# A change to a kernel

A Trainium2 kernel in raw Bass. Each change is traced through the code before it is run; then its result is given, and at the end why.

## The inputs

From the reference program:

~~~python
kernel_name = 'mk_gps_d1_gnn_r8_11a605'
~~~

The reference program's inputs, by name, type and shape:

~~~text
x: float32 [6250, 256]
src: int32 [106250]
dst: int32 [106250]
edge_attr_3: float32 [106250, 3]
L0_gnn_W: float32 [256, 256]
L0_gnn_a_src: float32 [8, 32]
L0_gnn_a_dst: float32 [8, 32]
L0_gnn_edge_W: float32 [256, 3]
L0_gnn_edge_b: float32 [256]
L0_gnn_bias: float32 [256]
L0_mix_W_qkv: float32 [256, 768]
L0_mix_b_qkv: float32 [768]
L0_mix_W_out: float32 [256, 256]
L0_mix_b_out: float32 [256]
L0_ffn_Wr: float32 [256, 8]
L0_ffn_br: float32 [8]
L0_ffn_ln_g: float32 [8, 256]
L0_ffn_ln_b: float32 [8, 256]
L0_ffn_W1: float32 [8, 256, 1024]
L0_ffn_b1: float32 [8, 1024]
L0_ffn_W2: float32 [8, 1024, 256]
L0_ffn_b2: float32 [8, 256]
~~~

## The kernel

This version passes the check below. Parts that the changes do not touch are left out, as marked.

~~~python
from contextlib import ExitStack
import numpy as np
import concourse.bass as bass
from concourse import mybir
F32 = mybir.dt.float32
I32 = mybir.dt.int32
BF16 = mybir.dt.bfloat16
ALU = mybir.AluOpType
ACT = mybir.ActivationFunctionType
AX = mybir.AxisListType
P = 128
N = 6250
C = 256
NT = -(-N // P)
NP = NT * P
LAST = N - (NT - 1) * P
HEADS, HD = 8, 32
E = 106250
EG = -(-E // P)
EP = EG * P
ROW = C + 2 * HEADS
REC = 32
CAP = 36
GS = 4
GMAX = CAP // GS
FRONT = 4
SO = 8
DC = 64
X = 8
FH = 1024
FT = 256
# ... lines 32 to 35 left out
class Chain:
    def __init__(self, eng, sem, per=0):
        self.eng, self.sem, self.per, self.base, self.k = eng, sem, per, 0, 0
    def tile(self, t):
        self.base, self.k = t * self.per, 0
    def end(self):
        assert self.k == self.per, self.k
    def step(self, ins):
        ins.then_inc(self.sem, 1)
# ... lines 45 to 50 stand in the diff
def after(eng, sem, value):
    if not isinstance(value, int) or value > 0:
        eng.wait_ge(sem, value)
def gate(eng, sem, value, passed):
    after(eng, sem, value)
    eng.sem_inc(passed, 1)
# ... lines 57 to 61 left out
def steps(eng, n, step, ring=2):
# ... lines 63 to 70 left out
def bc(ap, axis, n):
    shape = list(ap.shape)
    shape.insert(axis, n)
    return ap.unsqueeze(axis).to_broadcast(shape)
def at_tile(buf, t):
    return buf[:, bass.ds(t, 1), :].rearrange("p a c -> p (a c)")
# ... lines 77 to 83 stand in the diff
    v.wait_ge(mm, 1)
    ch.run(v.tensor_copy(tot, total[:, 0:c]))
    if pad is not None:
        pad(tot)
    ch.run(v.tensor_tensor_scan(off, ones[:, 0:c], tot, 0.0, ALU.mult, ALU.add))
# ... lines 89 to 102 stand in the diff
    ys = nc.dram_tensor("ys", [FMAX * FT, C], F32).ap()
    with ExitStack() as top:
        def sb(name, shape, dt=F32, ctx=top):
            return ctx.enter_context(nc.sbuf_tensor(name, shape, dt))
        def sem(name, ctx=top):
            return ctx.enter_context(nc.semaphore(name))
        def recycled(names, ctx):
            made = [nc.alloc_semaphore(name=name) for name in names]
            def clear():
                nc.clear_and_free_semaphores(made)
                nc.all_engine_barrier()
            ctx.callback(clear)
            return made
        psum = top.enter_context(nc.psum_tensor("psum", [P, 8 * 512], F32))
        bank = [psum[:, 512 * i:512 * i + 512] for i in range(8)]
        ident = sb("ident", [P, P])
        tri = sb("tri", [P, P])
        ones = sb("ones", [P, P])
        iota = sb("iota", [P, P])
        eps = sb("eps", [P, 1])
# ... lines 123 to 129 stand in the diff
        over = sb("over", [P, 1], I32)
        mask = sb("mask", [P, NT, CAP])
        ew = sb("ew", [P, 4, C], BF16)
# ... lines 133 to 136 left out
        passed = sem("passed")
        with ExitStack() as ph:
# ... lines 139 to 152 left out
            cen = sb("cen", [P, 6], ctx=ph)
            erow = sb("erow", [P, C], ctx=ph)
            esel = sb("esel", [P, 3], ctx=ph)
# ... lines 156 to 191 stand in the diff
                                         (bvc[:], bv_in), (wout[:], wout_in.rearrange(rows, p=P)), (bout[:], bout_in),
                                         (gbias[:], gbias_in), (whs[:, :, 0:C], whT_in.rearrange(rows, p=P)),
# ... lines 194 to 225 stand in the diff
                                          start=(o == 0), stop=(o == 1), skip_group_check=True)
                        for o in range(2):
                            pe.matmul(bank[1][:, 0:C], bvrep[:, o, :], wout[:, o, :], start=(o == 0), stop=(o == 1),
                                      skip_group_check=True)
                        for ic in range(2):
                            for o in range(2):
# ... lines 232 to 272 stand in the diff
                        ch.run(v.tensor_scalar(cen[:], cen[:], -1.0 / C, None, ALU.mult))
                        for o in range(2):
                            for a in range(2):
                                ch.step(v.tensor_scalar(wqk[:, o, a, :], wqk[:, o, a, :], cen[:, 2 * o + a:2 * o + a + 1], None, ALU.add))
                            ch.step(v.tensor_scalar(bqk[:, o, :], bqk[:, o, :], cen[:, 4 + o:5 + o], None, ALU.add))
# ... lines 278 to 283 stand in the diff
                        ch.run(v.tensor_copy(epart[:, 2, :], erest[:]))
                        ch.run(v.tensor_scalar(erest[:], epart[:, 0, :], esel[:, 0:1], None, ALU.mult))
# ... lines 286 to 290 left out
                        v.wait_ge(prep_mm, 1)
                        ch.step(v.tensor_copy(wmo[:].rearrange("p o c -> p (o c)"), bank[0][:]))
                        ch.step(v.tensor_copy(whs[:, :, C:ROW], bank[2][:, 0:32].rearrange("p (o c) -> p o c", o=2)))
# ... lines 294 to 335 stand in the diff
                        gi = info[:, :, 0]
                        ch.run(v.tensor_scalar(slots, dmax[:], float(GS + 1), float(CAP), ALU.max, ALU.min))
                        ch.run(v.tensor_scalar(groups, slots, float(GS - 1), None, ALU.add))
# ... lines 339 to 368 left out
                        slot = bc(iota[:, 0:CAP], 1, NT)
                        past = onehot[:, 0:NT * CAP].rearrange("p (t s) -> p t s", t=NT)
                        ch.step(v.tensor_tensor(mask[:], slot, bc(lead, 2, CAP), ALU.is_lt))
# ... lines 372 to 424 stand in the diff
                tab = sb("tab", [P, 2, ROW], ctx=nd)
                qk = sb("qk", [P, 2, 2, C], ctx=nd)
# ... lines 427 to 437 left out
                c_ln, c_post, c_act, c_end = (sem(s, nd) for s in ("c_ln", "c_post", "c_act", "c_end"))
                ld_x, x_ready, var_ready, sd_ready, xn_ready, xt_mm, xt_ready, q_mm, h_mm, m_mm = (
                    sem(s, nd) for s in ("ld_x", "x_ready", "var_ready", "sd_ready", "xn_ready", "xt_mm",
                                         "xt_ready", "q_mm", "h_mm", "m_mm"))
                qk_ready, k2_ready, q4_ready, k2n_ready, k4_ready, g_mm, q2n_ready, m_added = (
                    sem(s, nd) for s in ("qk_ready", "k2_ready", "q4_ready", "k2n_ready", "k4_ready", "g_mm",
                                         "q2n_ready", "m_added"))
                tab_ready, zero_ready, ss_ready, rs_ready, gt_ready, kv_mm = (
                    sem(s, nd) for s in ("tab_ready", "zero_ready", "ss_ready", "rs_ready", "gt_ready", "kv_mm"))
                st_zero = sem("st_zero", nd)
                st_tab = [sem(f"st_tab{i}", nd) for i in range(2)]
                st_q = [sem(f"st_q{i}", nd) for i in range(2)]
                XT, QP, HP, MP, GP, CP = bank[0], bank[1], bank[2], bank[3], bank[4], bank[5]
                with nc.Block() as block:
                    @block.sync
                    def _(sp):
                        v3 = x[0:(NT - 1) * P, :].rearrange("(t p) c -> p t c", p=P)
                        for a in range(4):
                            sp.dma_start(xm[:, 12 * a:12 * a + 12, :], v3[:, 12 * a:12 * a + 12, :]).then_inc(ld_x, 16)
                        sp.wait_ge(x_ready, 1)
                        sp.dma_start(xm[0:LAST, NT - 1, :], x[(NT - 1) * P:N, :]).then_inc(ld_x, 16)
                        sp.wait_ge(zero_ready, 1)
                        sp.dma_start(xs.rearrange("(r p) c -> p r c", p=P), bc(zero[:, 0:C], 1, (FMAX + 2) * FT // P)).then_inc(st_zero, 16)
                        sp.dma_start(ys.rearrange("(r p) c -> p r c", p=P), bc(zero[:, 0:C], 1, FMAX * FT // P)).then_inc(st_zero, 16)
                        def store(t, b):
                            after(sp, tab_ready, t + 1)
                            sp.dma_start(table[bass.ds(t * P, P), :], tab[:, b, :]).then_inc(st_tab[b], 16)
                            after(sp, q2n_ready, t + 1)
                            sp.dma_start(q2d[bass.ds(t * P, P), :], q2r[:, b, :]).then_inc(st_q[b], 16)
# ... lines 467 to 473 left out
                    def _(pe):
# ... lines 475 to 477 left out
                        def project(t, b):
                            after(pe, xn_ready, t + 1)
                            after(pe, xt_ready, t)
                            for o in range(2):
                                mm = pe.transpose(XT[:, P * o:P * o + P], xn[:, b, P * o:P * o + P], ident[:])
                            mm.then_inc(xt_mm, 1)
                            for ps, w, width, free, done in (
# ... lines 485 to 489 left out
                                for o in range(2):
                                    mm = pe.matmul(ps[:, 0:width], xT[:, b, P * o:P * o + P], w[:, o, :],
                                                   start=(o == 0), stop=(o == 1))
                                mm.then_inc(done, 1)
                        def sums(t, b, n):
                            after(pe, k2n_ready, t + 1)
                            after(pe, k4_ready, t + 1)
                            for o in range(2):
# ... lines 498 to 501 left out
                                mm = pe.matmul(CP[:, 2 + o:3 + o], k4[0:n, b, P * o:P * o + P], ones[0:n, 0:1],
                                               start=False, stop=False, skip_group_check=True)
                            mm.then_inc(g_mm, 1)
                        def step(t, b):
                            if not (isinstance(t, int) and t == NT):
                                project(t, b)
                            if not (isinstance(t, int) and t == 0):
                                sums(t - 1, 1 - b, LAST if isinstance(t, int) and t == NT else P)
                        steps(pe, NT + 1, step)
                        pe.wait_ge(gt_ready, 1)
                        for cb in range(2):
                            for o in range(2):
                                mm = pe.matmul(XT[:, C * cb:C * cb + C], gts[:, o, P * cb:P * cb + P], wmo[:, o, :],
# ... lines 515 to 517 left out
                    def _(act):
                        def first(t, b):
# ... lines 520 to 536 left out
                        def step(t, b):
                            if not (isinstance(t, int) and t == NT):
                                first(t, b)
                            if not (isinstance(t, int) and t == 0):
                                squares(t - 1, 1 - b)
# ... lines 542 to 589 left out
                        def step(t, b):
                            if not (isinstance(t, int) and t == NT):
                                first(t, b)
                            if not (isinstance(t, int) and t == 0):
                                second(t - 1, 1 - b)
# ... lines 595 to 609 left out
        with ExitStack() as ed:
# ... lines 611 to 628 left out
            with ExitStack() as eb:
# ... lines 630 to 639 left out
                RT = [bank[4].bitcast(BF16), bank[5].bitcast(BF16)]
                AC = [bank[6], bank[7]]
# ... lines 642 to 653 left out
                    def _(sp):
                        def store(t, b):
                            after(sp, oo_ready, t + 1)
                            sp.dma_start(aggs[bass.ds(t * P, P), :], oo[:, b, :]).then_inc(st_oo[b], 16)
                        steps(sp, NT, store)
                        sp.wait_ge(st_oo[0], 16 * 25)
                        sp.wait_ge(st_oo[1], 16 * 24)
# ... lines 661 to 874 left out
                    def _(sp):
                        def tile(t, j):
                            sp.dma_start(oo[:, 0, :], aggs[bass.ds(t * P, P), :]).then_inc(ld_row, 16)
                            after(sp, row_done, j + 1)
                            sp.dma_start(aggs[bass.ds(t * P, P), :], oo[:, 1, :]).then_inc(st_row, 16)
                            after(sp, st_row, 16 * j + 16)
                            sp.sem_inc(passed, 1)
                        over_tiles(sp, tile)
# ... lines 883 to 916 left out
                    def _(act):
                        def chunk(q):
                            after(act, turned, q + 1)
                            act.copy(recT[:, 0, 0:SG, :].rearrange("p k e -> p (k e)"), RT[0][:, 0:SG * P]).then_inc(rec_ready, 1)
                            after(act, al_ready, q + 1)
                            act.activation(pr[:, 0, 0:(SO + 1) * HEADS], al[:, 0, 0:(SO + 1) * HEADS], ACT.Exp).then_inc(exp_ready, 1)
                        over_tiles(act, lambda t, j: over_chunks(act, t, chunk))
# ... lines 924 to 992 left out
        with ExitStack() as ro:
# ... lines 994 to 1008 left out
            both = sb("both", [P, X * NT], ctx=ro)
# ... lines 1010 to 1027 left out
            QT, MX, UT, LG = bank[0], bank[1], bank[2], bank[3]
            with nc.Block() as block:
                @block.sync
                def _(sp):
                    sp.dma_start(wr[:], wr_in.rearrange("(o p) c -> p o c", p=P)).then_inc(ld_wr, 16)
                    sp.dma_start(br[:], br_in).then_inc(ld_wr, 16)
                    def load(t, b):
                        after(sp, q_mm, t - 1)
                        sp.dma_start(qrow[:, b, :], q2d[bass.ds(t * P, P), :]).then_inc(ld_q[b], 16)
                    steps(sp, NT, load)
# ... lines 1038 to 1078 left out
                    def step(t, b):
                        if not (isinstance(t, int) and t == NT):
                            mix(t, b)
                        if not (isinstance(t, int) and t == 0):
                            router(t - 1, 1 - b)
# ... lines 1084 to 1089 left out
                def _(act):
                    def first(t, b):
# ... lines 1092 to 1102 left out
                    def step(t, b):
                        if not (isinstance(t, int) and t == NT):
                            first(t, b)
                        if not (isinstance(t, int) and t == 0):
                            second(t - 1, 1 - b)
# ... lines 1108 to 1118 left out
                def _(v):
                    ln = Chain(v, c_ln, 6)
                    def first(t, b):
# ... lines 1122 to 1148 left out
                    def step(t, b):
                        if not (isinstance(t, int) and t == NT):
                            first(t, b)
                        if not (isinstance(t, int) and t == 0):
                            second(t - 1, 1 - b)
# ... lines 1154 to 1157 left out
                    top, tmp = small[:, 1, :], small[:, 2, :]
# ... lines 1159 to 1163 left out
                    v.sem_inc(ex_in, 1)
# ... lines 1165 to 1184 left out
                    v.sem_inc(cnt_ready, 1)
                    def pad(tot):
# ... lines 1187 to 1190 left out
                        ch.run(v.tensor_copy(tot, int_a[:]))
                        ch.run(v.tensor_tensor_scan(small[:, 3, 0:X], ones[:, 0:X], tot, 0.0, ALU.mult, ALU.add))
                        ch.run(v.tensor_copy(xinfo[:, X, 0:1], small[:, 3, X - 1:X]))
# ... lines 1194 to 1200 stand in the diff
                        ch.run(v.tensor_reduce(tmp, over(hot[:]), AX.X, ALU.add))
                        ch.run(v.tensor_copy(xplace[:, :, k], tmp))
                    v.sem_inc(place_ready, 1)
        with ExitStack() as ff:
# ... lines 1205 to 1214 left out
            ld_b, ld_xr, x_mm, xt_ready, h_mm, gelu_done, y_mm, y_out, y_stored, st_y, w_used, y_free, y_rows = (
                sem("f_" + s, ff) for s in ("ld_b", "ld_xr", "x_mm", "xt_ready", "h_mm", "gelu_done", "y_mm", "y_out",
                                            "y_stored", "st_y", "w_used", "y_free", "y_rows"))
            ld_w = [sem(f"f_ld_w{i}", ff) for i in range(2)]
            FM = FH // P
            HB = bank[1:5]
# ... lines 1221 to 1223 left out
            with nc.Block() as block:
                @block.sync
                def _(sp):
                    def rows(i):
                        return xs[bass.ds(i * FT, FT), :].rearrange("(r p) c -> p r c", p=P)
                    sp.sem_inc(y_stored, 1)
                    sp.dma_start(xr[:], rows(0)).then_inc(ld_xr, 16)
                    for dst, src in ((fb1[:], b1_in), (fb2[:].rearrange("p e c -> p (e c)"), b2_in), (lng[:], lng_in),
                                     (lnb[:], lnb_in)):
                        sp.dma_start(dst, src).then_inc(ld_b, 16)
# ... lines 1234 to 1236 left out
                    with sp.Fori(0, n) as i:
# ... lines 1238 to 1240 left out
                        sp.dma_start(ys[bass.ds(i * FT, FT), :].rearrange("(r p) c -> p r c", p=P), yo[:]).then_inc(st_y, 16)
                        after(sp, st_y, (i + 1) * 16)
                        sp.sem_inc(y_stored, 1)
# ... lines 1244 to 1246 left out
                def _(pool):
                    for e in range(X):
                        after(pool, w_used, e - 1)
                        pool.dma_start(fw1[:, e % 2, :, :], w1[e].rearrange("(o p) f -> p o f", p=P)).then_inc(ld_w[e % 2], 16)
                        pool.dma_start(fw2[:, e % 2, :, :], w2[e].rearrange("(m p) c -> p m c", p=P)).then_inc(ld_w[e % 2], 16)
                @block.tensor
                def _(pe):
                    def turn(i):
                        after(pe, ld_xr, (i + 1) * 16)
                        for o in range(2):
                            for r in range(2):
                                mm = pe.transpose(bank[0][:, FT * o + P * r:FT * o + P * r + P], xr[:, r, P * o:P * o + P], ident[:])
                        mm.then_inc(x_mm, 1)
                    turn(0)
                    for e in range(X):
                        n, before = tiles_of(pe, e)
                        pe.wait_ge(ld_w[e % 2], 32 * (e // 2 + 1))
                        with pe.Fori(0, n) as c:
                            i = pe.snap(before + c)
                            after(pe, xt_ready, i + 1)
                            for m in range(FM):
                                after(pe, gelu_done, i * FM + m + 1)
                                for o in range(2):
                                    mm = pe.matmul(HB[m % 4][:, 0:FT], fw1[:, e % 2, o, P * m:P * m + P], xT[:, o, :],
# ... lines 1271 to 1273 left out
                            for r in range(2):
                                if r == 0:
                                    after(pe, y_free, i + 1)
                                for m in range(FM):
                                    if r == 0:
                                        after(pe, gelu_done, i * FM + m + 5)
                                    mm = pe.matmul(bank[5 + r][:, 0:C], hT[:, m, P * r:P * r + P], fw2[:, e % 2, m, :],
# ... lines 1281 to 1284 left out
                def _(act):
                    act.sem_inc(gelu_done, 4)
                    act.wait_ge(ld_b, 64)
                    for e in range(X):
                        n, before = tiles_of(act, e)
                        with act.Fori(0, n) as c:
                            i = act.snap(before + c)
                            for m in range(FM):
                                after(act, h_mm, i * FM + m + 1)
                                act.activation(hT[:, m, :], HB[m % 4][:, 0:FT], ACT.Gelu,
                                               bias=fb1[:, FM * e + m:FM * e + m + 1]).then_inc(gelu_done, 1)
                @block.vector
                def _(v):
# ... lines 1298 to 1335 left out
                def _(pool):
                    def fetch(t, b):
                        after(pool, o_ready, t - R + 1)
                        pool.tensor_copy(cidx[:, b, :], at_tile(xplace, t)).then_inc(c_pool, 1)
                        gate(pool, c_pool, t + 1, passed)
                        for k in range(2):
                            pool.indirect_dma_start(yrow[:, b, k, :], None, ys,
                                                    bass.IndirectOffsetOnAxis(ap=cidx[:, b, k:k + 1], axis=0)).then_inc(ld_y[b], 16)
                    steps(pool, NT, fetch, R)
# ... lines 1345 to 1353 left out
                    def step(t, b):
                        after(v, st_o[b], 4 * (t - b))
                        add(t, b)
                    steps(v, NT, step, R)
                @block.sync
                def _(sp):
                    def store(t, b):
                        after(sp, o_ready, t + 1)
                        if isinstance(t, int) and t == NT - 1:
                            sp.dma_start(out[t * P:N, :], orow[0:LAST, b, :]).then_inc(st_o[b], 16)
                        else:
                            sp.dma_start(out[bass.ds(t * P, P), :], orow[:, b, :]).then_inc(st_o[b], 16)
                    steps(sp, NT, store, R)
                    for b in range(R):
                        sp.wait_ge(st_o[b], 16 * (NT // R + (b < NT % R)))
# ... lines 1369 to 1375 left out
        pad = np.full((EP - E,) + v.shape[1:], fill, v.dtype)
# ... lines 1377 to 1413 left out
~~~

## The check

Each version is built for the chip and then run in the instruction-level simulator with its race detector on. The run must end, and the outputs must be finite and agree with the reference within bounds. A version can fail by a data race, a semaphore race, a deadlock, NaN or inf, wrong values, a read of memory that it has not written, or a refusal by the build. The simulator fills memory that was never written with NaN and refuses most reads of bytes that still belong to an earlier tile.

## Change 1, to the kernel above

~~~diff
--- before.py
+++ after.py
@@ -45,6 +45,8 @@
         self.k += 1
     def wait(self):
         self.eng.wait_ge(self.sem, self.base + self.k)
+    def lag(self, n):
+        self.eng.wait_ge(self.sem, self.base + self.k - n)
     def run(self, ins):
         self.step(ins)
         self.wait()
@@ -77,7 +79,7 @@
 def places(v, ch, mm, onehot, scan, small, below, total, ones, classes, pad):
     c = classes
     cnt, tot, off, row = small[:, 0, 0:c], small[:, 4, 0:c], small[:, 5, 0:c], small[:, 6, 0:c]
-    ch.run(v.tensor_tensor_scan(scan[:], ones[:, 0:1].to_broadcast([P, onehot.shape[1]]), onehot[:], 0.0,
+    ch.run(v.tensor_tensor_scan(scan, ones[:, 0:1].to_broadcast([P, onehot.shape[1]]), onehot, 0.0,
                                 ALU.mult, ALU.add))
     ch.run(v.tensor_tensor_scan(row, ones[:, 0:c], cnt, 0.0, ALU.mult, ALU.add))
     ch.run(v.tensor_tensor(row, row, cnt, ALU.subtract))
@@ -89,14 +91,13 @@
     ch.run(v.tensor_tensor(off, off, tot, ALU.subtract))
     ch.run(v.tensor_tensor(off, off, row, ALU.subtract))
     ch.run(v.scalar_tensor_tensor(out=off, in0=below[:, 0:c], scalar=-1.0, in1=off, op0=ALU.add, op1=ALU.add))
-    s3 = scan[:].rearrange("p (c t) -> p c t", c=c)
+    s3 = scan.rearrange("p (c t) -> p c t", c=c)
     ch.run(v.tensor_tensor(s3, s3, bc(off, 2, onehot.shape[1] // c), ALU.add))
 def gps_kernel(nc, x, dst_i, src_i, attr, wqk_in, bqk_in, wvT_in, bv_in, wout_in, bout_in, gbias_in, whT_in,
                wh_in, asd_in, erow_in, wr_in, br_in, lng_in, lnb_in, w1, b1_in, w2, b2_in,
                ident_in, tri_in, sel_in, iota_in, node_in, out):
     table = nc.dram_tensor("table", [NP, ROW], F32).ap()
     recs = nc.dram_tensor("recs", [EP + FRONT, REC], BF16).ap()
-    meta = nc.dram_tensor("meta", [NP, 4], I32).ap()
     q2d = nc.dram_tensor("q2d", [NP, C], F32).ap()
     aggs = nc.dram_tensor("aggs", [NP, C], F32).ap()
     xs = nc.dram_tensor("xs", [(FMAX + 2) * FT, C], F32).ap()
@@ -123,7 +124,7 @@
         xm = sb("xm", [P, NT, C])
         kvo = sb("kvo", [P, 2, C])
         degs = sb("degs", [P, NT])
-        metas = sb("metas", [P, NT, 4], I32)
+        metas = sb("metas", [P, NT, 2], I32)
         place_i = sb("place_i", [P, NT], I32)
         fetch = sb("fetch", [P, NT + 1, 2], I32)
         info = sb("info", [P, NT, 6], I32)
@@ -156,36 +157,62 @@
             epart = sb("epart", [P, 3, C], BF16, ctx=ph)
             erest = sb("erest", [P, C], ctx=ph)
             with ExitStack() as hs:
-                zero_bf = sb("zero_bf", [P, 512], BF16, ctx=hs)
-                iota_bf = sb("iota_bf", [P, P], BF16, ctx=hs)
-                dsti = sb("dsti", [P, EG], I32, ctx=hs)
-                part_i = sb("part_i", [P, EG], I32, ctx=hs)
-                dlo = sb("dlo", [P, EG], ctx=hs)
-                dhi = sb("dhi", [P, EG], ctx=hs)
-                oh_lo = sb("oh_lo", [P, 3, P], BF16, ctx=hs)
-                oh_hi = sb("oh_hi", [P, 3, NT], BF16, ctx=hs)
+                BL = EG // 3
+                RG = EG // 3
+                part = xm[:].rearrange("p t c -> p (t c)")
+                FIT = NT * C // BL
+                rows_a = part.bitcast(I32)[:, 0:FIT * BL].rearrange("p (t s) -> p t s", t=FIT)
+                rows_b = sb("rows_b", [P, NT - FIT, BL], I32, ctx=hs)
+                def node_row(t):
+                    return rows_a[:, t, :] if t < FIT else rows_b[:, t - FIT, :]
+                onehot = part[:, 0:DC * NT]
+                scan = part[:, DC * NT:2 * DC * NT]
+                bndi = sb("bndi", [P, 3], I32, ctx=hs)
+                bndf = sb("bndf", [P, 3], ctx=hs)
+                diag = sb("diag", [P, 3, P], ctx=hs)
+                bnd = sb("bnd", [P, 3 * P], ctx=hs)
+                below = sb("below", [P, 4, 3 * P], ctx=hs)
+                nodes = sb("nodes", [P, NT], I32, ctx=hs)
+                nodef = sb("nodef", [P, NT], ctx=hs)
+                shift = sb("shift", [P, P], ctx=hs)
+                wrap = sb("wrap", [P, P], ctx=hs)
+                wcol = sb("wcol", [P, 2], ctx=hs)
+                blk = sb("blk", [P, NT], ctx=hs)
+                blki = sb("blki", [P, NT], I32, ctx=hs)
+                fine = sb("fine", [P, NT], ctx=hs)
+                first = sb("first", [P, NT + 1], ctx=hs)
                 deg = sb("deg", [P, NT], ctx=hs)
                 small = sb("small", [P, 8, DC], ctx=hs)
-                nodes = sb("nodes", [P, NT], I32, ctx=hs)
-                msrc = sb("msrc", [P, NT, 5], I32, ctx=hs)
-                mstage = sb("mstage", [P, 4, 5], I32, ctx=hs)
+                posi = sb("posi", [P, NT], I32, ctx=hs)
+                poslo = sb("poslo", [P, NT], ctx=hs)
+                poshi = sb("poshi", [P, NT], ctx=hs)
+                hot_hi = sb("hot_hi", [P, NT, NT], ctx=hs)
+                vals = sb("vals", [P, NT, 3, NT], ctx=hs)
                 dmax = sb("dmax", [P, NT], ctx=hs)
-                onehot = sb("onehot", [P, DC * NT], ctx=hs)
-                scan = sb("scan", [P, DC * NT], ctx=hs)
-                (ld_const, ld_w, ld_edge, dve_c, pe_c, act_c, pool_c, prep_ready, prep_mm, oh_lo_ready, oh_hi_ready, oh_used,
-                 hist_done, iota_ready, hi_ready, deg_ready, deg_mm, cnt_ready, cnt_mm, msrc_ready, degs_ready, dmax_ready,
-                 meta_in) = recycled(
-                    ("ld_const", "ld_w", "ld_edge", "t_dve", "t_pe", "t_act", "t_pool", "prep_ready", "prep_mm", "oh_lo_ready",
-                     "oh_hi_ready", "oh_used", "hist_done", "iota_ready", "hi_ready", "deg_ready", "deg_mm", "cnt_ready",
-                     "cnt_mm", "msrc_ready", "degs_ready", "dmax_ready", "meta_in"), hs)
-                st_meta = recycled([f"st_meta{i}" for i in range(4)], hs)
+                att = sb("att", [P, EG, 3], ctx=hs)
+                srci = sb("srci", [P, EG], I32, ctx=hs)
+                rest = sb("rest", [P, RG, 3], ctx=hs)
+                rec = sb("rec", [P, RG, REC], BF16, ctx=hs)
+                hot_lo = part[:, 0:NT * P].rearrange("p (t e) -> p t e", t=NT)
+                recs_v = recs[FRONT:FRONT + EP, :].rearrange("(p g) c -> p g c", p=P)
+                (ld_const, ld_bnd, ld_w, ld_att, dve_c, act_c, bnd_ready, bnd_mm, blk_ready, prep_ready, prep_mm,
+                 rec_split, rec_copied, st_rec, st_front) = recycled(
+                    ("ld_const", "ld_bnd", "ld_w", "ld_att", "t_dve", "t_act", "bnd_ready", "bnd_mm", "blk_ready",
+                     "prep_ready", "prep_mm", "rec_split", "rec_copied", "st_rec", "st_front"), hs)
+                (first_ready, next_mm, cnt_ready, cnt_mm, vals_ready, hot_ready, meta_mm, degs_ready, dmax_ready) = recycled(
+                    ("first_ready", "next_mm", "cnt_ready", "cnt_mm", "vals_ready", "hot_ready", "meta_mm",
+                     "degs_ready", "dmax_ready"), hs)
+                NC = 7
+                ld_rows = recycled([f"ld_rows{i}" for i in range(NC)], hs)
                 with nc.Block() as block:
                     @block.sync
                     def _(sp):
-                        for dst, src in ((ident, ident_in), (tri, tri_in), (iota, iota_in), (esel, sel_in),
-                                         (nodes, node_in)):
+                        sp.dma_start(bndi[:], dst_i.rearrange("p (k s) -> p k s", s=BL)[:, :, 0],
+                                     allow_slow_non_contiguous=True).then_inc(ld_bnd, 16)
+                        for dst, src in ((nodes, node_in), (ident, ident_in), (tri, tri_in), (iota, iota_in), (esel, sel_in)):
                             sp.dma_start(dst[:], src).then_inc(ld_const, 16)
-                        sp.dma_start(dsti[:], dst_i).then_inc(ld_edge, 16)
+                        sp.dma_start(att[:], attr).then_inc(ld_att, 16)
+                        sp.dma_start(srci[:], src_i).then_inc(ld_att, 16)
                         rows = "(o p) c -> p o c"
                         for dst, src in ((wqk[:].rearrange("p o a c -> p o (a c)"), wqk_in.rearrange(rows, p=P)),
                                          (bqk[:].rearrange("p a c -> p (a c)"), bqk_in), (wvT[:], wvT_in.rearrange(rows, p=P)),
@@ -194,32 +221,28 @@
                                          (wh[:], wh_in.rearrange(rows, p=P)), (asd[:], asd_in.rearrange(rows, p=P)),
                                          (erow[:], erow_in)):
                             sp.dma_start(dst, src).then_inc(ld_w, 16)
-                        for j in range(4):
-                            sp.wait_ge(st_meta[j], 16 * (NT // 4 + (j < NT % 4)))
-                        sp.dma_start(metas[:], meta.rearrange("(t p) c -> p t c", p=P)).then_inc(meta_in, 16)
+                        for k in range(3):
+                            sp.wait_ge(rec_copied, k + 1)
+                            if k == 0:
+                                sp.dma_start(recs[0:FRONT, :], rec[0:FRONT, 0, :]).then_inc(st_front, 16)
+                            sp.dma_start(recs_v[:, RG * k:RG * k + RG, :], rec[:]).then_inc(st_rec, 16)
+                        sp.wait_ge(st_rec, 48)
                     @block.gpsimd
                     def _(pool):
-                        pool.wait_ge(msrc_ready, 1)
-                        def place(t, j, n):
-                            if n is not None:
-                                gate(pool, st_meta[j], n, passed)
-                            pool.tensor_copy(mstage[:, j, :], msrc[:, bass.ds(t, 1), :].rearrange("p a c -> p (a c)")).then_inc(pool_c, 1)
-                            gate(pool, pool_c, t + 1, passed)
-                            pool.indirect_dma_start(meta, bass.IndirectOffsetOnAxis(ap=mstage[:, j, 4:5], axis=0),
-                                                    mstage[:, j, 0:4], None).then_inc(st_meta[j], 16)
-                        for j in range(4):
-                            place(j, j, None)
-                        with pool.Fori(1, NT // 4) as i:
-                            for j in range(4):
-                                place(4 * i + j, j, 16 * i)
-                        for j in range(NT % 4):
-                            place(NT - NT % 4 + j, j, 16 * (NT // 4))
+                        blocks = dst_i.rearrange("p (k s) -> (p k) s", s=BL)
+                        for t in range(NT):
+                            if t % NC == 0:
+                                pool.wait_ge(blk_ready, t // NC + 1)
+                            pool.indirect_dma_start(node_row(t), None, blocks,
+                                                    bass.IndirectOffsetOnAxis(ap=blki[:, t:t + 1], axis=0)).then_inc(ld_rows[t // NC], 16)
                         pool.wait_ge(degs_ready, 1)
                         pool.partition_all_reduce(dmax[:], degs[:], P, bass.bass_isa.ReduceOp.max).then_inc(dmax_ready, 1)
                     @block.tensor
                     def _(pe):
+                        pe.wait_ge(bnd_ready, 1)
+                        pe.matmul(bank[3][:, 0:3 * P], ones[:], diag[:].rearrange("p k e -> p (k e)"), start=True,
+                                  stop=True).then_inc(bnd_mm, 1)
                         pe.wait_ge(prep_ready, 1)
-                        pe.wait_ge(ld_w, 16 * 11)
                         for ic in range(2):
                             for o in range(2):
                                 pe.matmul(bank[0][:, C * ic:C * ic + C], wvT[:, o, P * ic:P * ic + P], wout[:, o, :],
@@ -232,41 +255,60 @@
                                 mm = pe.matmul(bank[2][:, 16 * ic:16 * ic + 16], wh[:, o, P * ic:P * ic + P], asd[:, o, :],
                                                start=(o == 0), stop=(o == 1), skip_group_check=True)
                         mm.then_inc(prep_mm, 1)
-                        pe.matmul(bank[3][:, 0:NT], zero_bf[:, 0:P], zero_bf[:, 0:NT], start=True, stop=False,
-                                  skip_group_check=True)
-                        with pe.Fori(0, EG // 3) as i:
-                            for j in range(3):
-                                g = 3 * i + j
-                                pe.wait_ge(oh_hi_ready, g + 1)
-                                pe.wait_ge(oh_lo_ready, g + 1)
-                                pe.matmul(bank[3][:, 0:NT], oh_lo[:, j, :], oh_hi[:, j, :], start=False, stop=False,
-                                          skip_group_check=True).then_inc(oh_used, 1)
-                        pe.matmul(bank[3][:, 0:NT], zero_bf[:, 0:P], zero_bf[:, 0:NT], start=False, stop=True,
-                                  skip_group_check=True).then_inc(hist_done, 1)
-                        pe.wait_ge(deg_ready, 1)
-                        pe.matmul(bank[4][:, 0:NT], tri[:], deg[:], start=True, stop=True)
-                        pe.matmul(bank[5][:, 0:NT], ones[:], deg[:], start=True, stop=True).then_inc(deg_mm, 1)
+                        pe.wait_ge(first_ready, 1)
+                        pe.matmul(bank[4][:, 0:NT], shift[:], first[:, 0:NT], start=True, stop=False)
+                        pe.matmul(bank[4][:, 0:NT], wrap[:], first[:, 1:NT + 1], start=False, stop=True).then_inc(next_mm, 1)
                         pe.wait_ge(cnt_ready, 1)
                         pe.matmul(bank[6][:, 0:DC], tri[:], small[:, 0, :], start=True, stop=True)
                         pe.matmul(bank[7][:, 0:DC], ones[:], small[:, 0, :], start=True, stop=True).then_inc(cnt_mm, 1)
+                        pe.wait_ge(vals_ready, 1)
+                        for t in range(NT):
+                            if t % NC == 0:
+                                pe.wait_ge(hot_ready, t // NC + 1)
+                            mm = pe.matmul(bank[5][:, 0:3 * NT], hot_lo[:, t, :], vals[:, t, :, :].rearrange("p a e -> p (a e)"),
+                                           start=(t == 0), stop=(t == NT - 1))
+                        mm.then_inc(meta_mm, 1)
+                    @block.scalar
+                    def _(act):
+                        ch = Chain(act, act_c)
+                        for k in range(3):
+                            act.wait_ge(rec_split, 2 * k + 1)
+                            for j in (1, 2):
+                                ch.run(act.copy(rec[:, :, 9 * j:9 * j + 9], rec[:, :, 0:9]))
+                            act.wait_ge(rec_split, 2 * k + 2)
+                            act.sem_inc(rec_copied, 1)
                     @block.vector
                     def _(v):
                         ch = Chain(v, dve_c)
-                        v.sem_inc(oh_used, 3)
                         ch.step(v.memset(ones[:], 1.0))
                         ch.step(v.memset(eps[:], LN_EPS))
-                        ch.step(v.memset(zero_bf[:], 0.0))
-                        ch.run(v.memset(ew[:], 0.0))
+                        ch.run(v.memset(first[:], float(E)))
                         v.wait_ge(ld_const, 16 * 5)
+                        v.wait_ge(ld_bnd, 16)
+                        ch.step(v.tensor_copy(nodef[:], nodes[:]))
+                        ch.run(v.tensor_copy(bndf[:], bndi[:]))
+                        for k in range(3):
+                            ch.step(v.tensor_scalar(diag[:, k, :], ident[:], bndf[:, k:k + 1], None, ALU.mult))
                         ch.step(v.tensor_copy(ident_bf[:], ident[:]))
-                        ch.run(v.tensor_copy(iota_bf[:], iota[:]))
-                        v.sem_inc(iota_ready, 1)
-                        v.wait_ge(ld_edge, 16)
-                        ch.run(v.tensor_scalar(part_i[:], dsti[:], 7, None, ALU.logical_shift_right))
-                        ch.run(v.tensor_copy(dhi[:], part_i[:]))
-                        v.sem_inc(hi_ready, 1)
-                        ch.run(v.tensor_scalar(part_i[:], dsti[:], 127, None, ALU.bitwise_and))
-                        ch.run(v.tensor_copy(dlo[:], part_i[:]))
+                        ch.step(v.tensor_scalar(wcol[:, 0:1], nodef[:, 0:1], -1.0, None, ALU.add))
+                        ch.run(v.tensor_scalar(wcol[:, 1:2], nodef[:, 0:1], 0.0, float(P + 4), ALU.is_equal, ALU.mult))
+                        v.sem_inc(bnd_ready, 1)
+                        ch.step(v.tensor_scalar(shift[:], iota[:], wcol[:, 0:1], None, ALU.is_equal))
+                        ch.run(v.tensor_scalar(wcol[:, 1:2], wcol[:, 1:2], -5.0, None, ALU.add))
+                        ch.step(v.tensor_scalar(wrap[:], iota[:], wcol[:, 1:2], None, ALU.is_equal))
+                        v.wait_ge(bnd_mm, 1)
+                        ch.run(v.tensor_copy(bnd[:], bank[3][:, 0:3 * P]))
+                        for c in range(NT // NC):
+                            ts = slice(NC * c, NC * c + NC)
+                            for t in range(NC * c, NC * c + NC):
+                                ch.lag(3)
+                                ch.step(v.tensor_scalar(below[:, t % 4, :], bnd[:], nodef[:, t:t + 1], None, ALU.is_lt, ALU.add,
+                                                        accum_out=blk[:, t:t + 1]))
+                            ch.wait()
+                            ch.run(v.tensor_scalar(blk[:, ts], blk[:, ts], -1.0, 0.0, ALU.add, ALU.max))
+                            ch.run(v.tensor_copy(blki[:, ts], blk[:, ts]))
+                            v.sem_inc(blk_ready, 1)
+                        ch.step(v.memset(ew[:], 0.0))
                         v.wait_ge(ld_w, 16 * 11)
                         ch.step(v.tensor_reduce(cen[:, 0:4], wqk[:].rearrange("p o a c -> p (o a) c"), AX.X, ALU.add))
                         ch.run(v.tensor_reduce(cen[:, 4:6], bqk[:], AX.X, ALU.add))
@@ -278,6 +320,22 @@
                             ch.step(v.tensor_scalar(bvrep[:, o, :], ones[:], bvc[:, o:o + 1], None, ALU.mult))
                         ch.run(v.tensor_copy(epart[:, 0, :], erow[:]))
                         v.sem_inc(prep_ready, 1)
+                        def records(k):
+                            g = slice(RG * k, RG * k + RG)
+                            if k:
+                                v.wait_ge(st_rec, 16 * k)
+                                v.wait_ge(st_front, 16)
+                            ch.run(v.tensor_copy(rec[:, :, 0:3], att[:, g, :]))
+                            ch.run(v.tensor_tensor(rest[:], att[:, g, :], rec[:, :, 0:3], ALU.subtract))
+                            ch.run(v.tensor_copy(rec[:, :, 3:6], rest[:]))
+                            ch.run(v.tensor_tensor(rest[:], rest[:], rec[:, :, 3:6], ALU.subtract))
+                            ch.run(v.tensor_copy(rec[:, :, 6:9], rest[:]))
+                            v.sem_inc(rec_split, 1)
+                            ch.step(v.memset(rec[:, :, 27:30], 1.0))
+                            ch.run(v.tensor_copy(rec[:].bitcast(I32)[:, :, REC // 2 - 1], srci[:, g]))
+                            v.sem_inc(rec_split, 1)
+                        v.wait_ge(ld_att, 32)
+                        records(0)
                         ch.run(v.tensor_tensor(erest[:], erow[:], epart[:, 0, :], ALU.subtract))
                         ch.run(v.tensor_copy(epart[:, 1, :], erest[:]))
                         ch.run(v.tensor_tensor(erest[:], erest[:], epart[:, 1, :], ALU.subtract))
@@ -294,42 +352,49 @@
                         ch.run(v.tensor_copy(bvo[:], bank[1][:, 0:C]))
                         ch.run(v.tensor_tensor(bmo[:], bvo[:], bout[:], ALU.add))
                         ch.run(v.tensor_tensor(bmo[:], bmo[:], gbias[:], ALU.add))
-                        k0 = ch.k
-                        with v.Fori(0, EG // 3) as i:
-                            for j in range(3):
-                                g = 3 * i + j
-                                v.wait_ge(oh_used, g + 1)
-                                v.tensor_scalar(oh_hi[:, j, :], iota_bf[:, 0:NT], dhi[:, bass.ds(g, 1)], None,
-                                                ALU.is_equal).then_inc(oh_hi_ready, 1)
-                                v.tensor_scalar(oh_lo[:, j, :], iota_bf[:], dlo[:, bass.ds(g, 1)], None,
-                                                ALU.is_equal).then_inc(oh_lo_ready, 1)
-                        v.wait_ge(hist_done, 1)
-                        ch.run(v.tensor_copy(deg[:], bank[3][:, 0:NT]))
-                        v.sem_inc(deg_ready, 1)
-                        cls, ptr, tmp = small[:, 1, 0:NT], small[:, 2, 0:NT], small[:, 3, 0:NT]
+                        records(1)
+                        records(2)
+                        for t in range(NT):
+                            if t % NC == 0:
+                                v.wait_ge(ld_rows[t // NC], 16 * NC)
+                            ch.lag(3)
+                            ch.step(v.tensor_scalar(below[:, t % 4, 0:BL], node_row(t), nodef[:, t:t + 1],
+                                                    None, ALU.is_lt, ALU.add, accum_out=fine[:, t:t + 1]))
+                        ch.wait()
+                        ch.run(v.scalar_tensor_tensor(out=first[:, 0:NT], in0=blk[:], scalar=float(BL), in1=fine[:],
+                                                      op0=ALU.mult, op1=ALU.add))
+                        v.sem_inc(first_ready, 1)
+                        v.wait_ge(next_mm, 1)
+                        ch.run(v.tensor_tensor(deg[:], bank[4][:, 0:NT], first[:, 0:NT], ALU.subtract))
+                        cls = small[:, 1, 0:NT]
                         ch.run(v.tensor_scalar(cls, deg[:], float(DC - 1), None, ALU.min))
-                        oh3 = onehot[:].rearrange("p (c t) -> p c t", c=DC)
+                        oh3 = onehot.rearrange("p (c t) -> p c t", c=DC)
                         ch.run(v.tensor_tensor(oh3, bc(iota[:, 0:DC], 2, NT), bc(cls, 1, DC), ALU.is_equal))
                         ch.run(v.tensor_reduce(small[:, 0, :], oh3, AX.X, ALU.add))
                         v.sem_inc(cnt_ready, 1)
-                        v.wait_ge(deg_mm, 1)
-                        ch.run(v.tensor_tensor_scan(tmp, ones[:, 0:NT], bank[5][:, 0:NT], 0.0, ALU.mult, ALU.add))
-                        ch.run(v.tensor_tensor(tmp, tmp, bank[5][:, 0:NT], ALU.subtract))
-                        ch.run(v.tensor_tensor(ptr, tmp, bank[4][:, 0:NT], ALU.add))
                         pos = small[:, 7, 0:NT]
                         places(v, ch, cnt_mm, onehot, scan, small, bank[6], bank[7], ones, DC, None)
-                        ch.run(v.tensor_tensor(scan[:], scan[:], onehot[:], ALU.mult))
-                        ch.run(v.tensor_reduce(pos, scan[:].rearrange("p (c t) -> p t c", c=DC), AX.X, ALU.add))
-                        ch.step(v.tensor_copy(msrc[:, :, 0], nodes[:]))
-                        ch.step(v.tensor_copy(msrc[:, :, 1], ptr))
-                        ch.step(v.tensor_copy(msrc[:, :, 2], deg[:]))
-                        ch.step(v.memset(msrc[:, :, 3], 0))
-                        ch.step(v.tensor_copy(msrc[:, :, 4], pos))
+                        ch.run(v.tensor_tensor(scan, scan, onehot, ALU.mult))
+                        ch.run(v.tensor_reduce(pos, scan.rearrange("p (c t) -> p t c", c=DC), AX.X, ALU.add))
                         ch.run(v.tensor_copy(place_i[:], pos))
-                        v.sem_inc(msrc_ready, 1)
-                        v.wait_ge(meta_in, 16)
-                        ch.run(v.tensor_copy(degs[:], metas[:, :, 2]))
+                        ch.step(v.tensor_scalar(posi[:], place_i[:], 127, None, ALU.bitwise_and))
+                        ch.run(v.tensor_scalar(blki[:], place_i[:], 7, None, ALU.logical_shift_right))
+                        ch.step(v.tensor_copy(poslo[:], posi[:]))
+                        ch.run(v.tensor_copy(poshi[:], blki[:]))
+                        ch.run(v.tensor_tensor(hot_hi[:], bc(iota[:, 0:NT], 1, NT), bc(poshi[:], 2, NT), ALU.is_equal))
+                        for j, what in enumerate((nodef[:], first[:, 0:NT], deg[:])):
+                            ch.step(v.tensor_tensor(vals[:, :, j, :], hot_hi[:], bc(what, 2, NT), ALU.mult))
+                        ch.wait()
+                        v.sem_inc(vals_ready, 1)
+                        for c in range(NT // NC):
+                            ts = slice(NC * c, NC * c + NC)
+                            ch.run(v.tensor_tensor(hot_lo[:, ts, :], bc(iota[:], 1, NC), bc(poslo[:, ts], 2, P), ALU.is_equal))
+                            v.sem_inc(hot_ready, 1)
+                        v.wait_ge(meta_mm, 1)
+                        ch.run(v.tensor_copy(degs[:], bank[5][:, 2 * NT:3 * NT]))
                         v.sem_inc(degs_ready, 1)
+                        ch.run(v.tensor_copy(metas[:].rearrange("p t c -> p c t"),
+                                             bank[5][:, 0:2 * NT].rearrange("p (c t) -> p c t", c=2)))
                         v.wait_ge(dmax_ready, 1)
                         slots, groups, lead, run = (small[:, i, 0:NT] for i in (0, 1, 2, 3))
                         upto = small[:, 4, 0:NT]
@@ -372,53 +437,6 @@
                         ch.run(v.tensor_tensor(past, slot, bc(upto, 2, CAP), ALU.is_ge))
                         ch.run(v.tensor_tensor(mask[:], mask[:], past, ALU.max))
                         ch.run(v.tensor_scalar(mask[:], mask[:], MASK, None, ALU.mult))
-            with ExitStack() as rc:
-                RG = EG // 3
-                att = sb("att", [P, EG, 3], ctx=rc)
-                srci = sb("srci", [P, EG], I32, ctx=rc)
-                rest = sb("rest", [P, RG, 3], ctx=rc)
-                rec = sb("rec", [P, RG, REC], BF16, ctx=rc)
-                ld_att, rec_split, rec_copied, st_rec, st_front, r_dve, r_act = (
-                    sem(s, rc) for s in ("ld_att", "rec_split", "rec_copied", "st_rec", "st_front", "r_dve", "r_act"))
-                recs_v = recs[FRONT:FRONT + EP, :].rearrange("(p g) c -> p g c", p=P)
-                with nc.Block() as block:
-                    @block.sync
-                    def _(sp):
-                        sp.dma_start(att[:], attr).then_inc(ld_att, 16)
-                        sp.dma_start(srci[:], src_i).then_inc(ld_att, 16)
-                        for k in range(3):
-                            sp.wait_ge(rec_copied, k + 1)
-                            if k == 0:
-                                sp.dma_start(recs[0:FRONT, :], rec[0:FRONT, 0, :]).then_inc(st_front, 16)
-                            sp.dma_start(recs_v[:, RG * k:RG * k + RG, :], rec[:]).then_inc(st_rec, 16)
-                        sp.wait_ge(st_rec, 48)
-                    @block.vector
-                    def _(v):
-                        ch = Chain(v, r_dve)
-                        v.wait_ge(ld_att, 32)
-                        for k in range(3):
-                            g = slice(RG * k, RG * k + RG)
-                            if k:
-                                v.wait_ge(st_rec, 16 * k)
-                                v.wait_ge(st_front, 16)
-                            ch.run(v.tensor_copy(rec[:, :, 0:3], att[:, g, :]))
-                            ch.run(v.tensor_tensor(rest[:], att[:, g, :], rec[:, :, 0:3], ALU.subtract))
-                            ch.run(v.tensor_copy(rec[:, :, 3:6], rest[:]))
-                            ch.run(v.tensor_tensor(rest[:], rest[:], rec[:, :, 3:6], ALU.subtract))
-                            ch.run(v.tensor_copy(rec[:, :, 6:9], rest[:]))
-                            v.sem_inc(rec_split, 1)
-                            ch.step(v.memset(rec[:, :, 27:30], 1.0))
-                            ch.run(v.tensor_copy(rec[:].bitcast(I32)[:, :, REC // 2 - 1], srci[:, g]))
-                            v.sem_inc(rec_split, 1)
-                    @block.scalar
-                    def _(act):
-                        ch = Chain(act, r_act)
-                        for k in range(3):
-                            act.wait_ge(rec_split, 2 * k + 1)
-                            for j in (1, 2):
-                                ch.run(act.copy(rec[:, :, 9 * j:9 * j + 9], rec[:, :, 0:9]))
-                            act.wait_ge(rec_split, 2 * k + 2)
-                            act.sem_inc(rec_copied, 1)
             with ExitStack() as nd:
                 xn = sb("xn", [P, 2, C], ctx=nd)
                 xT = sb("xT", [P, 2, C], ctx=nd)
@@ -1194,7 +1212,7 @@
                         ch.run(v.tensor_tensor(small[:, 3, 0:X], small[:, 3, 0:X], tot, ALU.subtract))
                         ch.run(v.tensor_copy(xinfo[:, 0:X, 1], small[:, 3, 0:X]))
                         ch.run(v.tensor_scalar(tot, tot, float(FT), None, ALU.mult))
-                    places(v, ch, cnt_mm, both, scan, small, bank[4], bank[5], ones, X, pad)
+                    places(v, ch, cnt_mm, both[:], scan[:], small, bank[4], bank[5], ones, X, pad)
                     s3 = scan[:].rearrange("p (c t) -> p c t", c=X)
                     for k, hot in enumerate((hot1, hot2)):
                         ch.run(v.tensor_tensor(hot[:], hot[:], s3, ALU.mult))
~~~

### Trace

1. Hunks. Constants: NT=49, EG=831, EP=106368, BL=RG=277, FIT=12544//277=45, NC=7.
- `Chain.lag(n)` waits for `base + k - n`.
- `places` and its last caller take APs; the `meta` DRAM tensor goes; `metas` becomes [P,49,2].
- New `hs` buffers; `rows_a`, `onehot`, `scan`, `hot_lo` alias `xm`; new semaphores.
- sync: strided load of `bndi`, loads of `att`, `srci`, record stores.
- pool: 49 gathers into `node_row(t)`.
- PE: banks 3, 4, 5 get new matmuls; the `ld_w` wait and the histogram go.
- scalar and vector: the records move in; `blk`, `fine`, `first`, `deg`, `vals` are computed.
- The `rc` block is removed.

2. Does SBUF fit? Bytes per partition. Top scope: `xm` 50176, four [P,P] constants 2048, `kvo` 2048, `mask` 7056, `ew` 2048, small tables about 2500: about 66 KB. `hs` scope: `rows_b` 4432, `diag` and `bnd` 3072, `below` 6144, `shift` and `wrap` 1024, `small` 2048, `hot_hi` 9604, `vals` 28812, `att` 9972, `srci` 3324, `rest` 3324, `rec` 17728, ten [P,49] rows about 2000: about 91.5 KB. The weights of `ph` are declared in lines left out, so the total cannot be formed. About 50 KB remain under 208 KiB.

3. Bounds inside `part` (12544 elements): `rows_a` ends at 45·277=12465, `scan` at 6272, `hot_lo` at 6272. `rows_b` serves t=45..48. All lie inside.

4. Is the aliasing of `xm` ordered? Gathers increment `ld_rows[t // 7]`; vector waits `16 * NC` = 112 at t=0, 7, …, 42, so all seven gathers of a group have landed. `ch.wait()` ends the row reads before `oh3` overwrites the bytes. `hot_lo` is written after the `ch.run` of `pos`, and PE reads it after `hot_ready`. The later `past = onehot[:, 0:NT * CAP]` write follows `v.wait_ge(meta_mm, 1)`, which rides on the last matmul. The Trainium skill, "TensorE: Matmul & The Clock Gate", states that matmuls finish in program order. The aliasing is ordered.

5. `ch.lag(3)`. With K steps before the loop, trip t waits K+t−3. Trip 4 waits K+1, the completion of trip 0, which wrote `below[:, 0]`. Trip 7 starts a new chunk after `ch.wait()` and two runs. The first loop starts with K=13: three memsets, two copies, three `diag`, three more steps, `shift`, `wcol`, `wrap`, `bnd` give 15 on recount, so the first wait is 12 and positive. Slot reuse is covered on every trip.

6. Bank 3 and its inputs. `v.sem_inc(bnd_ready, 1)` follows a `ch.run` that waits for all chain steps, so `ones` and `diag` are complete. The 384 columns fit one bank. `wcol[:, 0:1]` is done before `shift`; `wrap` follows the run on `wcol[:, 1:2]` and is complete at the `bnd` run, well before `first_ready`.

7. The removed `pe.wait_ge(ld_w, 16 * 11)`. PE still waits `prep_ready`, which vector raises after its own `v.wait_ge(ld_w, 16 * 11)`; 176 is the full count. The order holds through vector. `ew` memset is a step, covered by the run on `cen[:, 4:6]`.

8. `blki` is rewritten by `logical_shift_right`. The gathers read it earlier; vector has by then waited on all seven `ld_rows`. Gather indices: `blk` is clamped to at least 0 and its count of at most 384, less 1, is at most 383, and `blocks` has 384 rows.

9. Records and semaphores. Vector raises `rec_split` twice per k; scalar waits 2k+1 and 2k+2, then raises `rec_copied`. Sync stores after k+1; vector waits `st_rec` 16 and 32 and `st_front` 16 before rewriting `rec`. Only one `st_rec` DMA is in flight at a time, since store k+1 needs `records(k+1)`. Columns 0:9, 9:27, 27:30 and word 15 (30:32) cover all 32. Scalar touches 0:27 while vector writes 27:32, disjoint bytes. `bndi` has its own `ld_bnd`; `ld_const` 80 and `ld_att` 32 are full counts. Every recycled DMA semaphore is waited to its total before the clear: `st_rec` 48, `st_front` 16, each `ld_rows` 112. No cycle: sync issues `ld_w` loads before `rec_copied`, pool needs only `blk_ready` then `degs_ready`, and the PE waits follow vector's order of raises.

10. PSUM sharing. Vector reads bank 3 while PE waits on `prep_ready`. Banks 0–2 are read before `first_ready`. Bank 4 is read after `next_mm`; banks 6, 7 after `cnt_mm`; bank 5 twice after `meta_mm`, by vector alone. Each new vector instruction has at most one PSUM input. Both groups open with `start=True`; bank 5 is 147 columns wide.

11. Values. The method needs `dst_i` sorted. The old code stored records in input order and took `ptr` as the prefix sum of degrees, which addresses a node's edges only for sorted edges. With node = 128t+p: block b starts at edge 277b; `diag` column 128k+e holds `bnd[e,k]`, a permutation that a count ignores. count−1 is the last block starting below the node, so `first` = 277·blk + fine = number of edges with smaller dst. `shift[p,m]` = (m==p−1) gives out[m]=first[m+1]. `wrap` row 0 compares with 132−5=127, other rows with −5, so out[127,t]=first[0,t+1]; column 49 is E. The old `tri` and `ones` prefix confirms partition-fastest node order. All values are integers below 2^24.

12. Does padding spoil `first`? The fill value of the 118 padded edges is in lines left out. In the old histogram a fill with hi below 49 would have added 118 to a degree; a fill of at least 6272 adds none and, here, is never counted as below a node, giving first=E for padded nodes and deg[6271]=E−E=0. The constant `float(E)` agrees with that case. A fill such as 6271 also gives 0 at the last node.

13. `metas`. Bank 5 row m, column a·49+h holds the value of the node with pos = 128h+m, as `meta.rearrange("(t p) c -> p t c")` gave. Columns 0, 1 are node and pointer; degree goes straight to `degs`. Readers of `metas` are in lines left out. The copy is a `ch.run` before `dmax_ready` is awaited.

14. Legality. The fine count passes an I32 tensor with an fp32 pointer scalar, fp32 `below` and fp32 `accum_out`; the Trainium skill, "DVE: scalar operands, raw-bit mode, write accounting and state across instructions", rejects int32 for the accumulator read, whose target here is fp32. Shift and mask ops stay I32 to I32. The `bndi` load is 384 single-element descriptors, flagged as non-contiguous. The gather writes SBUF from a DRAM source at offset 0 with contiguous 277-element rows.

15. Weighing. No race, cycle, unwritten read or wrong count follows from the printed lines. The riskiest new access is the `past` write over `hot_lo` bytes that PE reads, closed by `v.wait_ge(meta_mm, 1)`; next is the gather into `xm`, closed by `v.wait_ge(ld_rows[t // NC], 16 * NC)`. Residual doubt lies in the unseen space total, the `accum_out` form and the padding fill. The version should pass.

Verdict before the run: it passes the check (chance of passing: 66 in 100).

### Result

The version passed the check. It also gave the right result on a Trainium2 chip.

## Why change 1 passed

A near version failed with a data race:

~~~text
RaceCondition: Single-core race (core 0)
WRITE(below) without proper synchronization with prior op WRITE(below) which is DVE instruction #16, but this WRITE is only synchronized with DVE instructions through #15.
Prior Instruction I-364 : DVE TensorScalarPtr wait:S[t_dve]>=15 out=[dt.float32@below_set:[[384, 128], [1, 384]], dt.float32@blk_set:[[49, 128], [1, 1]]] in=[dt.float32@bnd_set:[[384, 128], [1, 384]], dt.float32@nodef_set:[[49, 128], [1, 1]]] op0=AluOpType.is_lt reverse0=False op1=AluOpType.add reverse1=False apply_transpose=False is_tensor_scalar_addr=False is_scalar_tensor_tensor=False is_tensor_tensor_scan=False negate_second_output=False  update:S[t_dve]++1
[cut]
~~~

From that version to this one:

~~~diff
--- before.py
+++ after.py
@@ -46,4 +46,6 @@
     def wait(self):
         self.eng.wait_ge(self.sem, self.base + self.k)
+    def lag(self, n):
+        self.eng.wait_ge(self.sem, self.base + self.k - n)
     def run(self, ins):
         self.step(ins)
@@ -170,5 +172,5 @@
                 diag = sb("diag", [P, 3, P], ctx=hs)
                 bnd = sb("bnd", [P, 3 * P], ctx=hs)
-                below = sb("below", [P, 3 * P], ctx=hs)
+                below = sb("below", [P, 4, 3 * P], ctx=hs)
                 nodes = sb("nodes", [P, NT], I32, ctx=hs)
                 nodef = sb("nodef", [P, NT], ctx=hs)
@@ -300,5 +302,6 @@
                             ts = slice(NC * c, NC * c + NC)
                             for t in range(NC * c, NC * c + NC):
-                                ch.step(v.tensor_scalar(below[:], bnd[:], nodef[:, t:t + 1], None, ALU.is_lt, ALU.add,
+                                ch.lag(3)
+                                ch.step(v.tensor_scalar(below[:, t % 4, :], bnd[:], nodef[:, t:t + 1], None, ALU.is_lt, ALU.add,
                                                         accum_out=blk[:, t:t + 1]))
                             ch.wait()
@@ -355,5 +358,6 @@
                             if t % NC == 0:
                                 v.wait_ge(ld_rows[t // NC], 16 * NC)
-                            ch.step(v.tensor_scalar(rest[:].rearrange("p g c -> p (g c)")[:, 0:BL], node_row(t), nodef[:, t:t + 1],
+                            ch.lag(3)
+                            ch.step(v.tensor_scalar(below[:, t % 4, 0:BL], node_row(t), nodef[:, t:t + 1],
                                                     None, ALU.is_lt, ALU.add, accum_out=fine[:, t:t + 1]))
                         ch.wait()
~~~

The weakest place is the scratch output of the two counting loops. Each `tensor_scalar(..., accum_out=...)` writes a full-width result that no printed line reads, and in the near version successive trips are only `ch.step`, with no wait on the vector chain between them.

In the near version every trip wrote `below[:]`. The vector chain has 15 steps up to the `bnd` copy, so trip 0 is DVE instruction #16, I-364, with `wait:S[t_dve]>=15`. The later write, likely trip 1, is synchronized only through #15. The deciding rule comes from the message: two DVE writes to the same bytes need synchronization, a wait or an explicit drain between them, even though they are on one engine.

This version makes `below` `[P, 4, 3 * P]`, writes `below[:, t % 4, :]` and calls `ch.lag(3)`, which waits for `base + k - 3`. Trip 4 reuses slot 0 with k = 19 and waits for 16, the completion of trip 0. `ch.wait()` closes each chunk of 7. The `fine` loop gets the same ring; its near form, repeated writes into `rest`, has the same pattern, but its failure is not run.

The Trainium skill, "VectorE: DVE Perf Modes", measures stale data for same-engine read-after-write and gives no measurement for write-after-write. The near version on a chip is not run; since `below` is unread, harm there is unlikely.

The trace in hindsight. Step 5 decided it: trip 4 waits K+1 = 16, the completion of trip 0's write to `below[:, 0]`. Its "K=13" is false; the count is 15, as the step itself recounts and `t_dve>=15` confirms. Step 2's "ten [P,49] rows" is exact, but its list leaves out the 50-wide `first`, 200 bytes, which its rounding absorbs. Step 15 named `past` and the gathers as riskiest and left out the `below` ring, the place where the near version failed. Steps 2, 12 and 13 rested on left-out lines, and step 11 inferred sorted `dst_i`. The pass and the chip result settle the space total, the `accum_out` form, the padding fill and the `metas` readers for these inputs.

To carry over. When a raw Bass loop issues DVE instructions without a wait, as with `accum_out` counts, check the main output as well as the accumulator: each reuse of a scratch slot needs a wait that covers the earlier writer, or an explicit drain. For a ring of 4 slots, compute that the lagged wait reaches at least the completion of the trip 4 back.
